# A change to a kernel

A Trainium2 kernel in Tile. Each change is traced through the code before it is run; then its result is given, and at the end why.

## The inputs

From the reference program:

~~~python
kernel_name = 'mk_conv_preact_d1_conv_nchw128_9bf02f'
def setup_inputs(seed: int = 0):
    np.random.seed(seed)
    _w = jnp.asarray
    def _rec_inputs():
        import jax
        import jax.numpy as jnp
        _gk = jax.random.key(seed)
        x = -0.000296 + 1 * jax.random.normal(jax.random.fold_in(_gk, 1), (160, 128, 32, 32), jnp.float32)
        return x
    x = _rec_inputs()
    def _L0_conv_setup():
        import jax, jax.numpy as jnp
        import numpy as np
        N = 5
        IN_CH = 128
        OUT_CH = 128
        K = 3
        STRIDE = 1
        PAD = 1
        RES_DENOS = (3.0, 5.0)
        def _ste_floor(v):
            return v + jax.lax.stop_gradient(jnp.floor(v) - v)
        key = jax.random.key(seed)
        kx, ku = jax.random.split(key)
        D = IN_CH * OUT_CH * K * K
        x = jax.random.normal(kx, (160, IN_CH, 32, 32), dtype=jnp.float32)
        U = jax.random.normal(ku, (N, D), dtype=jnp.float32) * jnp.sqrt(2.0 / D).astype(jnp.float32)
        return {'x': x, 'U': U}
    _L0_conv_all = _L0_conv_setup()
    _L0_conv_in = {k: v for k, v in _L0_conv_all.items() if k in ('U', )}
    del _L0_conv_all
    return {
        "x": x,
        "L0_conv_U": _L0_conv_in["U"],
    }
~~~

## The kernel

This version passes the check below.

~~~python
from contextlib import ExitStack
import concourse.bass as bass
import concourse.tile as tile
from concourse import bass_isa, mybir
from concourse._compat import with_exitstack
from concourse.masks import make_identity
F32 = mybir.dt.float32
I32 = mybir.dt.int32
MM = mybir.dt.float16
ALU = mybir.AluOpType
AX = mybir.AxisListType
PSUM = bass.MemoryType.PSUM
N_SETS = 5
GROUP = 4
TAPS = 9
EPS = 1e-5
NB = 4
SCALE = 512.0
WIDEST = 128.0
ROUND = 12582912.0
class Steps:
    def __init__(self, nc, pool, us):
        self.nc = nc
        P = nc.NUM_PARTITIONS
        def col(tag, dt=F32):
            return pool.tile([P, 1], dt, tag=tag, name=tag)
        ext = pool.tile([P, 2, N_SETS], F32, tag="ext", name="ext")
        for n in range(N_SETS):
            nc.vector.tensor_reduce(ext[:, 0, n : n + 1], us[n], AX.X, ALU.max)
            nc.vector.tensor_reduce(ext[:, 1, n : n + 1], us[n], AX.X, ALU.min, negate=True)
        ext1 = pool.tile([P, 2], F32, tag="ext1", name="ext1")
        nc.vector.tensor_reduce(ext1, ext, AX.X, ALU.max)
        extg = pool.tile([P, 2], F32, tag="extg", name="extg")
        nc.gpsimd.partition_all_reduce(extg, ext1, P, bass_isa.ReduceOp.max)
        def divide_exact(tag, a, m):
            q0, rem, q1 = col(tag + "q0"), col(tag + "rem"), col(tag)
            nc.vector.tensor_scalar_mul(q0, a, 1.0 / m)
            nc.vector.scalar_tensor_tensor(rem, q0, -(m - 1.0), a, ALU.mult, ALU.add)
            nc.vector.tensor_sub(rem, rem, q0)
            nc.vector.scalar_tensor_tensor(q1, rem, 1.0 / m, q0, ALU.mult, ALU.add)
            return q1
        def parts(tag, s):
            r, nr, hi, lo = col(tag + "r"), col(tag + "nr"), col(tag + "hi"), col(tag + "lo")
            nc.vector.reciprocal(r, s)
            nc.vector.tensor_scalar_mul(nr, r, -1.0)
            nc.vector.tensor_single_scalar(
                hi.bitcast(I32), s.bitcast(I32), -4096, op=ALU.bitwise_and
            )
            nc.vector.tensor_sub(lo, s, hi)
            return r, nr, hi, lo
        span = col("span")
        nc.vector.tensor_add(span, extg[:, 0:1], extg[:, 1:2])
        self.s1 = divide_exact("s1", span, 3.0)
        self.s2 = divide_exact("s2", self.s1, 5.0)
        self.parts1 = parts("s1", self.s1)
        self.parts2 = parts("s2", self.s2)
        self.s2z = col("s2z")
        nc.vector.tensor_scalar_mul(self.s2z, self.s2, 1.0 / SCALE)
        big, far = col("big"), col("far")
        self.far = col("fari", I32)
        nc.vector.tensor_reduce(big, extg, AX.X, ALU.max)
        nc.vector.scalar_tensor_tensor(far, span, WIDEST, big, ALU.mult, ALU.is_lt)
        nc.vector.tensor_copy(self.far, far)
    def floor_div(self, k, v, n, t, parts):
        nc = self.nc
        r, nr, hi, lo = parts
        nc.vector.tensor_scalar(n, v, r, ROUND, ALU.mult, ALU.add)
        nc.vector.tensor_scalar_add(n, n, -ROUND)
        nc.vector.scalar_tensor_tensor(t, n, hi, v, ALU.mult, ALU.subtract)
        nc.vector.scalar_tensor_tensor(t, n, lo, t, ALU.mult, ALU.add)
        nc.vector.scalar_tensor_tensor(t, t, nr, n, ALU.mult, ALU.add)
        nc.vector.tensor_tensor(t, t, n, ALU.is_lt)
        nc.vector.tensor_sub(k, n, t)
    def quantise(self, pool, un, n):
        nc = self.nc
        FW = un.shape[1]
        nn, tt, k1, k2, v1 = (
            pool.tile([nc.NUM_PARTITIONS, FW], F32, tag=tag, name=f"{tag}_{n}")
            for tag in ("nn", "tt", "k1", "k2", "v1")
        )
        self.floor_div(k1, un, nn, tt, self.parts1)
        nc.vector.tensor_scalar_mul(v1, k1, self.s1)
        nc.vector.tensor_sub(un, un, v1)
        self.floor_div(k2, un, nn, tt, self.parts2)
        return k1, k2, v1
def group_mean_matrix(nc, pool):
    P = nc.NUM_PARTITIONS
    gavg = pool.tile([P, P // GROUP, GROUP], F32, tag="gavg", name="gavg")
    nc.gpsimd.memset(gavg, 1.0 / GROUP)
    nc.gpsimd.affine_select(
        out=gavg, in_=gavg, compare_op=ALU.is_ge, fill=0.0, base=0,
        pattern=[[-GROUP, P // GROUP], [0, GROUP]], channel_multiplier=1,
    )
    nc.gpsimd.affine_select(
        out=gavg, in_=gavg, compare_op=ALU.is_ge, fill=0.0, base=GROUP - 1,
        pattern=[[GROUP, P // GROUP], [0, GROUP]], channel_multiplier=-1,
    )
    return gavg.rearrange("p g k -> p (g k)")
def group_statistics(nc, small, psum, gavg, mhalf, images, scale, name):
    P = nc.NUM_PARTITIONS
    nb = len(images)
    half = images[0].shape[1] // 2
    mv = small.tile([P, nb, 2], F32, tag="mv", name=f"mv{name}")
    for j, image in enumerate(images):
        st = small.tile([P, 2, 6], F32, tag="st", name=f"st{name}_{j}")
        for h in range(2):
            nc.vector.bn_stats(st[:, h, :], image[:, h * half : (h + 1) * half])
        nc.vector.bn_aggr(mv[:, j, :], st)
    pg = psum.tile([P, 2, nb], F32, tag="pg", name=f"pg{name}")
    nc.tensor.matmul(pg[:, 0, :], gavg, mv[:, :, 0], start=True, stop=True)
    gm = small.tile([P, nb], F32, tag="gm", name=f"gm{name}")
    nc.vector.tensor_copy(gm, pg[:, 0, :])
    dv = small.tile([P, nb], F32, tag="dv", name=f"dv{name}")
    nc.vector.tensor_sub(dv, mv[:, :, 0], gm)
    nc.vector.tensor_mul(dv, dv, dv)
    nc.vector.tensor_add(dv, dv, mv[:, :, 1])
    nc.tensor.matmul(pg[:, 1, :], gavg, dv, start=True, stop=True)
    ve = small.tile([P, nb], F32, tag="ve", name=f"ve{name}")
    nc.vector.tensor_scalar_add(ve, pg[:, 1, :], EPS)
    rstd = small.tile([P, nb], F32, tag="rstd", name=f"rstd{name}")
    nc.gpsimd.tensor_tensor(rstd, ve, mhalf, ALU.pow)
    if scale != 1.0:
        nc.vector.tensor_scalar_mul(rstd, rstd, scale)
    return gm, rstd
def general_path(tc, keep, steps, x, u, out):
    nc = tc.nc
    IMGS, C, H, W = x.shape
    P = nc.NUM_PARTITIONS
    FW = C * TAPS
    xv = x.rearrange("(b n) c h w -> n c b (h w)", n=N_SETS)
    ov = out.rearrange("(b n) c h w -> n c b (h w)", n=N_SETS)
    uv = u.rearrange("n (o f) -> n o f", o=C)
    far = nc.values_load(steps.far[0:1, 0:1], min_val=0, max_val=1)
    with tc.If(far > 0), ExitStack() as ctx:
        one = ctx.enter_context(tc.tile_pool(name="g_one", bufs=1))
        psum = ctx.enter_context(tc.tile_pool(name="g_psum", bufs=1, space=PSUM))
        ident = one.tile([P, P], F32, tag="ident", name="g_ident")
        make_identity(nc, ident)
        gavg = group_mean_matrix(nc, one)
        mhalf = one.tile([P, 1], F32, tag="mhalf", name="g_mhalf")
        nc.gpsimd.memset(mhalf, -0.5)
        pad = one.tile([P, H + 2, W + 2], F32, tag="pad", name="g_pad")
        nc.gpsimd.memset(pad, 0.0)
        for n in range(N_SETS):
            un = one.tile([P, FW], F32, tag="u", name=f"g_u{n}")
            nc.sync.dma_start(un, uv[n])
            k1, k2, v1 = steps.quantise(one, un, f"g{n}")
            nc.vector.scalar_tensor_tensor(k2, k2, steps.s2, v1, ALU.mult, ALU.add)
            wt = one.tile([P, TAPS, C], F32, tag="wt", name=f"g_wt{n}")
            w3 = k2.rearrange("o (i k) -> o i k", k=TAPS)
            for k in range(TAPS):
                pt = psum.tile([P, C], F32, tag="pt", name=f"g_pt{n}_{k}")
                nc.tensor.transpose(pt, w3[:, :, k], ident)
                nc.scalar.copy(wt[:, k, :], pt)
            with tc.For_i(0, IMGS // N_SETS, 1) as b:
                xt = one.tile([P, H * W], F32, tag="xt", name=f"g_xt{n}")
                nc.sync.dma_start(xt, xv[n, :, bass.ds(b, 1), :])
                gm, rstd = group_statistics(
                    nc, one, psum, gavg, mhalf, [xt], 1.0, f"g{n}"
                )
                nc.vector.tensor_scalar(
                    pad[:, 1 : H + 1, 1 : W + 1],
                    xt.rearrange("p (h w) -> p h w", w=W),
                    gm, rstd, ALU.subtract, ALU.mult,
                )
                pc = psum.tile([P, 2, H * W // 2], F32, tag="pc", name=f"g_pc{n}")
                for tap in range(TAPS):
                    kh, kw = divmod(tap, 3)
                    for h in range(2):
                        r0 = h * (H // 2) + kh
                        nc.tensor.matmul(
                            pc[:, h, :].rearrange("p (h w) -> p h w", w=W),
                            wt[:, tap, :],
                            pad[:, r0 : r0 + H // 2, kw : kw + W],
                            start=(tap == 0),
                            stop=(tap == TAPS - 1),
                        )
                xh = xt.rearrange("p (h f) -> p h f", h=2)
                nc.vector.tensor_add(xh, xh, pc)
                nc.sync.dma_start(ov[n, :, bass.ds(b, 1), :], xt)
def main_path(tc, keep, x, u, out):
    nc = tc.nc
    IMGS, C, H, W = x.shape
    P = nc.NUM_PARTITIONS
    assert C == P and H * W == 1024
    PIX = H * W
    HALF = PIX // 2
    HROWS = H // 2
    FW = C * TAPS
    n_chunks = IMGS // (N_SETS * NB)
    xv = x.rearrange("(b n) c h w -> n c b (h w)", n=N_SETS)
    ov = out.rearrange("(b n) c h w -> n c b (h w)", n=N_SETS)
    uv = u.rearrange("n (o f) -> n o f", o=C)
    ctx = ExitStack()
    const = ctx.enter_context(tc.tile_pool(name="const", bufs=1))
    qpool = ctx.enter_context(tc.tile_pool(name="quant", bufs=1))
    xpool = ctx.enter_context(tc.tile_pool(name="x", bufs=4))
    zpool = ctx.enter_context(tc.tile_pool(name="z", bufs=2))
    small = ctx.enter_context(tc.tile_pool(name="small", bufs=3))
    ps_conv = ctx.enter_context(tc.tile_pool(name="ps_conv", bufs=3, space=PSUM))
    ps_stat = ctx.enter_context(tc.tile_pool(name="ps_stat", bufs=1, space=PSUM))
    ps_tr = ctx.enter_context(tc.tile_pool(name="ps_tr", bufs=1, space=PSUM))
    us = []
    for n in range(N_SETS):
        un = const.tile([P, FW], F32, tag=f"u{n}", name=f"u{n}")
        nc.scalar.dma_start(un, uv[n])
        us.append(un)
    ident = const.tile([P, P], F32, tag="ident", name="ident")
    make_identity(nc, ident)
    gavg = group_mean_matrix(nc, const)
    mhalf = const.tile([P, NB], F32, tag="mhalf", name="mhalf")
    nc.gpsimd.memset(mhalf, -0.5)
    parts_pool = ctx.enter_context(tc.tile_pool(name="parts", bufs=6))
    steps = Steps(nc, keep, us)
    def make_weights(n):
        k1, k2, _ = steps.quantise(qpool, us[n], n)
        nc.vector.scalar_tensor_tensor(k2, k1, 5.0, k2, ALU.mult, ALU.add)
        wt = const.tile([P, TAPS, C], MM, tag=f"wt{n}", name=f"wt{n}")
        k3 = k2.rearrange("o (i k) -> o i k", k=TAPS)
        for t0 in range(0, TAPS, 4):
            cnt = min(4, TAPS - t0)
            pt = ps_tr.tile([P, 4, C], F32, tag="pt", name=f"pt{n}_{t0}")
            for k in range(cnt):
                nc.tensor.transpose(pt[:, k, :], k3[:, :, t0 + k], ident)
            nc.scalar.copy(wt[:, t0 : t0 + cnt, :], pt[:, :cnt, :])
        return wt
    def load(g):
        n, c = divmod(g, n_chunks)
        xt = xpool.tile([P, NB, PIX], F32, tag="xt", name=f"xt{g}")
        nc.sync.dma_start(xt, xv[n, :, c * NB : (c + 1) * NB, :])
        return xt
    def statistics(g, xt):
        images = [xt[:, j, :] for j in range(NB)]
        return group_statistics(nc, small, ps_stat, gavg, mhalf, images, SCALE, g)
    def split(g, j, xt, gm, rstd):
        z = zpool.tile([P, PIX], F32, tag="z", name=f"z{g}_{j}")
        nc.vector.tensor_scalar(
            z, xt[:, j, :], gm[:, j : j + 1], rstd[:, j : j + 1], ALU.subtract, ALU.mult
        )
        hi = parts_pool.tile([P, H, W], MM, tag="hi", name=f"hi{g}_{j}")
        lo = parts_pool.tile([P, H, W], MM, tag="lo", name=f"lo{g}_{j}")
        hi_flat, lo_flat = (t.rearrange("p h w -> p (h w)") for t in (hi, lo))
        nc.scalar.copy(hi_flat, z)
        nc.vector.tensor_sub(lo_flat, z, hi_flat)
        return hi, lo
    tap_order = [4, 0, 1, 2, 3, 5, 6, 7, 8]
    def conv(g, j, xt, wt, pair):
        pc = ps_conv.tile([P, 2, HALF], F32, tag="pc", name=f"pc{g}_{j}")
        for tap in tap_order:
            dh, dw = tap // 3 - 1, tap % 3 - 1
            c0, c1 = max(0, -dw), W - max(0, dw)
            for part in range(2):
                for h in range(2):
                    r0 = max(h * HROWS, -dh)
                    r1 = min((h + 1) * HROWS, H - dh)
                    nc.tensor.matmul(
                        pc[:, h, :].rearrange("p (h w) -> p h w", w=W)[
                            :, r0 - h * HROWS : r1 - h * HROWS, c0:c1
                        ],
                        wt[:, tap, :],
                        pair[part][:, r0 + dh : r1 + dh, c0 + dw : c1 + dw],
                        start=(tap == tap_order[0] and part == 0),
                        stop=(tap == tap_order[-1] and part == 1),
                    )
        xj = xt[:, j, :].rearrange("p (h f) -> p h f", h=2)
        nc.vector.scalar_tensor_tensor(xj, pc, steps.s2z, xj, ALU.mult, ALU.add)
    total = N_SETS * n_chunks
    ahead = 3
    xts = {g: load(g) for g in range(min(ahead, total))}
    wts = {0: make_weights(0)}
    norm = statistics(0, xts[0])
    pairs = [split(0, j, xts[0], *norm) for j in range(2)]
    for g in range(total):
        n, c = divmod(g, n_chunks)
        xt = xts.pop(g)
        for j in range(NB):
            if j == 1 and g + 1 < total:
                norm_next = statistics(g + 1, xts[g + 1])
            if j < 2:
                pairs.append(split(g, j + 2, xt, *norm))
            elif g + 1 < total:
                pairs.append(split(g + 1, j - 2, xts[g + 1], *norm_next))
            conv(g, j, xt, wts[n], pairs.pop(0))
            if j == 0 and g + ahead < total:
                xts[g + ahead] = load(g + ahead)
            if j == 2 and c == 1 and n + 1 < N_SETS:
                wts[n + 1] = make_weights(n + 1)
        if g + 1 < total:
            norm = norm_next
        nc.scalar.dma_start(ov[n, :, c * NB : (c + 1) * NB, :], xt)
    ctx.close()
    return steps
@with_exitstack
def preact_conv_kernel(
    ctx: ExitStack,
    tc: tile.TileContext,
    x: bass.AP,
    u: bass.AP,
    out: bass.AP,
):
    keep = ctx.enter_context(tc.tile_pool(name="keep", bufs=1))
    steps = main_path(tc, keep, x, u, out)
    general_path(tc, keep, steps, x, u, out)
_INS = ["x", "L0_conv_U"]
_OUTS = [((160, 128, 32, 32), "float32")]
def kernel(**inputs):
    import numpy as _np
    import concourse.bacc as _bacc
    import concourse.tile as _tile
    from concourse import mybir as _mybir
    from concourse.bass_utils import run_bass_kernel_spmd as _run
    nc = _bacc.Bacc("TRN2", target_bir_lowering=False, num_devices=1)
    arrays, args = {}, []
    for name in _INS:
        a = _np.ascontiguousarray(inputs[name])
        arrays[f"in_{name}_dram"] = a
        args.append(nc.dram_tensor(f"in_{name}_dram", a.shape, _mybir.dt.from_np(a.dtype), kind="ExternalInput").ap())
    for i, (shape, dtype) in enumerate(_OUTS):
        dt = _mybir.dt.from_np(_np.dtype(dtype))
        args.append(nc.dram_tensor(f"out_{i}_dram", shape, dt, kind="ExternalOutput").ap())
    with _tile.TileContext(nc) as tc:
        preact_conv_kernel(tc, *args)
    r = _run(nc, [arrays], core_ids=[0])
    got = tuple(r.results[0][f"out_{i}_dram"] for i in range(len(_OUTS)))
    return got[0]
~~~

## The check

Each version is built for the chip and then run in the instruction-level simulator with its race detector on. The run must end, and the outputs must be finite and agree with the reference within bounds. A version can fail by a data race, a semaphore race, a deadlock, NaN or inf, wrong values, a read of memory that it has not written, or a refusal by the build. The simulator fills memory that was never written with NaN and refuses most reads of bytes that still belong to an earlier tile. Tile gives a tile its slot at its first write; tiles of one tag take their slots in the order in which the code first writes them, while other ready work may be reordered; a deadlock over slots is found when the kernel is built. The race detector takes semaphore waits and drains, with what follows from them, as order. Queue order serves between TensorE's matmuls and transposes, except in the row-tile case below; on another engine it does not order a compute instruction's write after an earlier compute instruction's read, whatever the distance. It also counts as data races, when nothing orders them, two engines on one PSUM bank and 32-partition quadrant, reads included; two matmuls from different row tiles of one tiling mode into one bank and quadrant; and two Pool instructions in which different Q7 cores both read or both write the same 16 partitions, the cores being counted from each operand's start partition. A wait on an engine's compute instruction covers its earlier compute instructions. Most reads of SBUF or PSUM bytes last written under another tensor's name are refused, padding included.

## Change 1, to the kernel above

~~~diff
--- before.py
+++ after.py
@@ -1,37 +1,35 @@
 from contextlib import ExitStack
 import concourse.bass as bass
 import concourse.tile as tile
-from concourse import bass_isa, mybir
+from concourse import mybir
 from concourse._compat import with_exitstack
 from concourse.masks import make_identity
 F32 = mybir.dt.float32
 I32 = mybir.dt.int32
 MM = mybir.dt.float16
 ALU = mybir.AluOpType
+ACTF = mybir.ActivationFunctionType
 AX = mybir.AxisListType
 PSUM = bass.MemoryType.PSUM
 N_SETS = 5
 GROUP = 4
 TAPS = 9
+ROW = 3
 EPS = 1e-5
 NB = 4
 SCALE = 512.0
 WIDEST = 128.0
 ROUND = 12582912.0
 class Steps:
-    def __init__(self, nc, pool, us):
+    def __init__(self, nc, pool):
         self.nc = nc
-        P = nc.NUM_PARTITIONS
-        def col(tag, dt=F32):
-            return pool.tile([P, 1], dt, tag=tag, name=tag)
-        ext = pool.tile([P, 2, N_SETS], F32, tag="ext", name="ext")
-        for n in range(N_SETS):
-            nc.vector.tensor_reduce(ext[:, 0, n : n + 1], us[n], AX.X, ALU.max)
-            nc.vector.tensor_reduce(ext[:, 1, n : n + 1], us[n], AX.X, ALU.min, negate=True)
-        ext1 = pool.tile([P, 2], F32, tag="ext1", name="ext1")
-        nc.vector.tensor_reduce(ext1, ext, AX.X, ALU.max)
-        extg = pool.tile([P, 2], F32, tag="extg", name="extg")
-        nc.gpsimd.partition_all_reduce(extg, ext1, P, bass_isa.ReduceOp.max)
+        self.pool = pool
+        self.s2z = self.col("s2z")
+        self.far = self.col("fari", I32)
+    def col(self, tag, dt=F32):
+        return self.pool.tile([self.nc.NUM_PARTITIONS, 1], dt, tag=tag, name=tag)
+    def from_range(self, extg):
+        nc, col = self.nc, self.col
         def divide_exact(tag, a, m):
             q0, rem, q1 = col(tag + "q0"), col(tag + "rem"), col(tag)
             nc.vector.tensor_scalar_mul(q0, a, 1.0 / m)
@@ -51,38 +49,38 @@
         span = col("span")
         nc.vector.tensor_add(span, extg[:, 0:1], extg[:, 1:2])
         self.s1 = divide_exact("s1", span, 3.0)
+        self.parts1 = parts("s1", self.s1)
         self.s2 = divide_exact("s2", self.s1, 5.0)
-        self.parts1 = parts("s1", self.s1)
         self.parts2 = parts("s2", self.s2)
-        self.s2z = col("s2z")
         nc.vector.tensor_scalar_mul(self.s2z, self.s2, 1.0 / SCALE)
         big, far = col("big"), col("far")
-        self.far = col("fari", I32)
         nc.vector.tensor_reduce(big, extg, AX.X, ALU.max)
         nc.vector.scalar_tensor_tensor(far, span, WIDEST, big, ALU.mult, ALU.is_lt)
         nc.vector.tensor_copy(self.far, far)
     def floor_div(self, k, v, n, t, parts):
         nc = self.nc
         r, nr, hi, lo = parts
-        nc.vector.tensor_scalar(n, v, r, ROUND, ALU.mult, ALU.add)
-        nc.vector.tensor_scalar_add(n, n, -ROUND)
-        nc.vector.scalar_tensor_tensor(t, n, hi, v, ALU.mult, ALU.subtract)
-        nc.vector.scalar_tensor_tensor(t, n, lo, t, ALU.mult, ALU.add)
-        nc.vector.scalar_tensor_tensor(t, t, nr, n, ALU.mult, ALU.add)
-        nc.vector.tensor_tensor(t, t, n, ALU.is_lt)
-        nc.vector.tensor_sub(k, n, t)
-    def quantise(self, pool, un, n):
+        yield nc.vector.tensor_scalar(n, v, r, ROUND, ALU.mult, ALU.add)
+        yield nc.vector.tensor_scalar_add(n, n, -ROUND)
+        yield nc.vector.scalar_tensor_tensor(t, n, hi, v, ALU.mult, ALU.subtract)
+        yield nc.vector.scalar_tensor_tensor(t, n, lo, t, ALU.mult, ALU.add)
+        yield nc.vector.scalar_tensor_tensor(t, t, nr, n, ALU.mult, ALU.add)
+        yield nc.vector.tensor_tensor(t, t, n, ALU.is_lt)
+        yield nc.vector.tensor_sub(k, n, t)
+    def quantise(self, pool, un, name, combine):
         nc = self.nc
-        FW = un.shape[1]
-        nn, tt, k1, k2, v1 = (
-            pool.tile([nc.NUM_PARTITIONS, FW], F32, tag=tag, name=f"{tag}_{n}")
-            for tag in ("nn", "tt", "k1", "k2", "v1")
-        )
-        self.floor_div(k1, un, nn, tt, self.parts1)
-        nc.vector.tensor_scalar_mul(v1, k1, self.s1)
-        nc.vector.tensor_sub(un, un, v1)
-        self.floor_div(k2, un, nn, tt, self.parts2)
-        return k1, k2, v1
+        nn, tt, k1, k2, v1, rest = (
+            pool.tile(list(un.shape), F32, tag=tag, name=f"{tag}_{name}")
+            for tag in ("nn", "tt", "k1", "k2", "v1", "rest")
+        )
+        yield from self.floor_div(k1, un, nn, tt, self.parts1)
+        yield nc.vector.tensor_scalar_mul(v1, k1, self.s1)
+        yield nc.vector.tensor_sub(rest, un, v1)
+        yield from self.floor_div(k2, rest, nn, tt, self.parts2)
+        yield combine(k1, k2, v1)
+def run(steps):
+    for _ in steps:
+        pass
 def group_mean_matrix(nc, pool):
     P = nc.NUM_PARTITIONS
     gavg = pool.tile([P, P // GROUP, GROUP], F32, tag="gavg", name="gavg")
@@ -96,40 +94,55 @@
         pattern=[[GROUP, P // GROUP], [0, GROUP]], channel_multiplier=-1,
     )
     return gavg.rearrange("p g k -> p (g k)")
-def group_statistics(nc, small, psum, gavg, mhalf, images, scale, name):
-    P = nc.NUM_PARTITIONS
-    nb = len(images)
-    half = images[0].shape[1] // 2
-    mv = small.tile([P, nb, 2], F32, tag="mv", name=f"mv{name}")
-    for j, image in enumerate(images):
-        st = small.tile([P, 2, 6], F32, tag="st", name=f"st{name}_{j}")
+class Statistics:
+    def __init__(self, nc, small, psum, gavg, mhalf, nb, scale, name):
+        self.nc, self.small, self.psum, self.gavg, self.mhalf = nc, small, psum, gavg, mhalf
+        self.nb, self.scale, self.name = nb, scale, name
+        self.mv = self.tile("mv", [nb, 2])
+    def tile(self, tag, shape):
+        return self.small.tile(
+            [self.nc.NUM_PARTITIONS, *shape], F32, tag=tag, name=f"{tag}{self.name}"
+        )
+    def image(self, j, image):
+        half = image.shape[1] // 2
+        st = self.small.tile(
+            [self.nc.NUM_PARTITIONS, 2, 6], F32, tag="st", name=f"st{self.name}_{j}"
+        )
         for h in range(2):
-            nc.vector.bn_stats(st[:, h, :], image[:, h * half : (h + 1) * half])
-        nc.vector.bn_aggr(mv[:, j, :], st)
-    pg = psum.tile([P, 2, nb], F32, tag="pg", name=f"pg{name}")
-    nc.tensor.matmul(pg[:, 0, :], gavg, mv[:, :, 0], start=True, stop=True)
-    gm = small.tile([P, nb], F32, tag="gm", name=f"gm{name}")
-    nc.vector.tensor_copy(gm, pg[:, 0, :])
-    dv = small.tile([P, nb], F32, tag="dv", name=f"dv{name}")
-    nc.vector.tensor_sub(dv, mv[:, :, 0], gm)
-    nc.vector.tensor_mul(dv, dv, dv)
-    nc.vector.tensor_add(dv, dv, mv[:, :, 1])
-    nc.tensor.matmul(pg[:, 1, :], gavg, dv, start=True, stop=True)
-    ve = small.tile([P, nb], F32, tag="ve", name=f"ve{name}")
-    nc.vector.tensor_scalar_add(ve, pg[:, 1, :], EPS)
-    rstd = small.tile([P, nb], F32, tag="rstd", name=f"rstd{name}")
-    nc.gpsimd.tensor_tensor(rstd, ve, mhalf, ALU.pow)
-    if scale != 1.0:
-        nc.vector.tensor_scalar_mul(rstd, rstd, scale)
-    return gm, rstd
+            self.nc.vector.bn_stats(st[:, h, :], image[:, h * half : (h + 1) * half])
+        self.nc.vector.bn_aggr(self.mv[:, j, :], st)
+    def means(self):
+        self.pg = self.psum.tile(
+            [self.nc.NUM_PARTITIONS, 2, self.nb], F32, tag="pg", name=f"pg{self.name}"
+        )
+        self.nc.tensor.matmul(
+            self.pg[:, 0, :], self.gavg, self.mv[:, :, 0], start=True, stop=True
+        )
+    def deviations(self):
+        nc, mv = self.nc, self.mv
+        self.gm = self.tile("gm", [self.nb])
+        nc.vector.tensor_copy(self.gm, self.pg[:, 0, :])
+        self.dv = self.tile("dv", [self.nb])
+        nc.vector.tensor_sub(self.dv, mv[:, :, 0], self.gm)
+        nc.vector.tensor_mul(self.dv, self.dv, self.dv)
+        nc.vector.tensor_add(self.dv, self.dv, mv[:, :, 1])
+    def variances(self):
+        self.nc.tensor.matmul(self.pg[:, 1, :], self.gavg, self.dv, start=True, stop=True)
+    def scales(self):
+        nc = self.nc
+        ve = self.tile("ve", [self.nb])
+        nc.vector.tensor_scalar_add(ve, self.pg[:, 1, :], EPS)
+        self.rstd = self.tile("rstd", [self.nb])
+        nc.gpsimd.tensor_tensor(self.rstd, ve, self.mhalf[:, : self.nb], ALU.pow)
+        if self.scale != 1.0:
+            nc.gpsimd.tensor_scalar_mul(self.rstd, self.rstd, self.scale)
 def general_path(tc, keep, steps, x, u, out):
     nc = tc.nc
     IMGS, C, H, W = x.shape
     P = nc.NUM_PARTITIONS
-    FW = C * TAPS
     xv = x.rearrange("(b n) c h w -> n c b (h w)", n=N_SETS)
     ov = out.rearrange("(b n) c h w -> n c b (h w)", n=N_SETS)
-    uv = u.rearrange("n (o f) -> n o f", o=C)
+    uv = u.rearrange("n (o i k) -> n o i k", o=C, k=TAPS)
     far = nc.values_load(steps.far[0:1, 0:1], min_val=0, max_val=1)
     with tc.If(far > 0), ExitStack() as ctx:
         one = ctx.enter_context(tc.tile_pool(name="g_one", bufs=1))
@@ -142,26 +155,32 @@
         pad = one.tile([P, H + 2, W + 2], F32, tag="pad", name="g_pad")
         nc.gpsimd.memset(pad, 0.0)
         for n in range(N_SETS):
-            un = one.tile([P, FW], F32, tag="u", name=f"g_u{n}")
+            un = one.tile([P, C, TAPS], F32, tag="u", name=f"g_u{n}")
             nc.sync.dma_start(un, uv[n])
-            k1, k2, v1 = steps.quantise(one, un, f"g{n}")
-            nc.vector.scalar_tensor_tensor(k2, k2, steps.s2, v1, ALU.mult, ALU.add)
+            wn = one.tile([P, C, TAPS], F32, tag="w", name=f"g_w{n}")
+            def combine(k1, k2, v1, wn=wn):
+                return nc.vector.scalar_tensor_tensor(
+                    wn, k2, steps.s2, v1, ALU.mult, ALU.add
+                )
+            run(steps.quantise(one, un, f"g{n}", combine))
             wt = one.tile([P, TAPS, C], F32, tag="wt", name=f"g_wt{n}")
-            w3 = k2.rearrange("o (i k) -> o i k", k=TAPS)
             for k in range(TAPS):
                 pt = psum.tile([P, C], F32, tag="pt", name=f"g_pt{n}_{k}")
-                nc.tensor.transpose(pt, w3[:, :, k], ident)
+                nc.tensor.transpose(pt, wn[:, :, k], ident)
                 nc.scalar.copy(wt[:, k, :], pt)
             with tc.For_i(0, IMGS // N_SETS, 1) as b:
                 xt = one.tile([P, H * W], F32, tag="xt", name=f"g_xt{n}")
                 nc.sync.dma_start(xt, xv[n, :, bass.ds(b, 1), :])
-                gm, rstd = group_statistics(
-                    nc, one, psum, gavg, mhalf, [xt], 1.0, f"g{n}"
-                )
+                stats = Statistics(nc, one, psum, gavg, mhalf, 1, 1.0, f"g{n}")
+                stats.image(0, xt)
+                stats.means()
+                stats.deviations()
+                stats.variances()
+                stats.scales()
                 nc.vector.tensor_scalar(
                     pad[:, 1 : H + 1, 1 : W + 1],
                     xt.rearrange("p (h w) -> p h w", w=W),
-                    gm, rstd, ALU.subtract, ALU.mult,
+                    stats.gm, stats.rstd, ALU.subtract, ALU.mult,
                 )
                 pc = psum.tile([P, 2, H * W // 2], F32, tag="pc", name=f"g_pc{n}")
                 for tap in range(TAPS):
@@ -178,118 +197,274 @@
                 xh = xt.rearrange("p (h f) -> p h f", h=2)
                 nc.vector.tensor_add(xh, xh, pc)
                 nc.sync.dma_start(ov[n, :, bass.ds(b, 1), :], xt)
-def main_path(tc, keep, x, u, out):
-    nc = tc.nc
-    IMGS, C, H, W = x.shape
-    P = nc.NUM_PARTITIONS
-    assert C == P and H * W == 1024
-    PIX = H * W
-    HALF = PIX // 2
-    HROWS = H // 2
-    FW = C * TAPS
-    n_chunks = IMGS // (N_SETS * NB)
-    xv = x.rearrange("(b n) c h w -> n c b (h w)", n=N_SETS)
-    ov = out.rearrange("(b n) c h w -> n c b (h w)", n=N_SETS)
-    uv = u.rearrange("n (o f) -> n o f", o=C)
-    ctx = ExitStack()
-    const = ctx.enter_context(tc.tile_pool(name="const", bufs=1))
-    qpool = ctx.enter_context(tc.tile_pool(name="quant", bufs=1))
-    xpool = ctx.enter_context(tc.tile_pool(name="x", bufs=4))
-    zpool = ctx.enter_context(tc.tile_pool(name="z", bufs=2))
-    small = ctx.enter_context(tc.tile_pool(name="small", bufs=3))
-    ps_conv = ctx.enter_context(tc.tile_pool(name="ps_conv", bufs=3, space=PSUM))
-    ps_stat = ctx.enter_context(tc.tile_pool(name="ps_stat", bufs=1, space=PSUM))
-    ps_tr = ctx.enter_context(tc.tile_pool(name="ps_tr", bufs=1, space=PSUM))
-    us = []
-    for n in range(N_SETS):
-        un = const.tile([P, FW], F32, tag=f"u{n}", name=f"u{n}")
-        nc.scalar.dma_start(un, uv[n])
-        us.append(un)
-    ident = const.tile([P, P], F32, tag="ident", name="ident")
-    make_identity(nc, ident)
-    gavg = group_mean_matrix(nc, const)
-    mhalf = const.tile([P, NB], F32, tag="mhalf", name="mhalf")
-    nc.gpsimd.memset(mhalf, -0.5)
-    parts_pool = ctx.enter_context(tc.tile_pool(name="parts", bufs=6))
-    steps = Steps(nc, keep, us)
-    def make_weights(n):
-        k1, k2, _ = steps.quantise(qpool, us[n], n)
-        nc.vector.scalar_tensor_tensor(k2, k1, 5.0, k2, ALU.mult, ALU.add)
-        wt = const.tile([P, TAPS, C], MM, tag=f"wt{n}", name=f"wt{n}")
-        k3 = k2.rearrange("o (i k) -> o i k", k=TAPS)
-        for t0 in range(0, TAPS, 4):
-            cnt = min(4, TAPS - t0)
-            pt = ps_tr.tile([P, 4, C], F32, tag="pt", name=f"pt{n}_{t0}")
-            for k in range(cnt):
-                nc.tensor.transpose(pt[:, k, :], k3[:, :, t0 + k], ident)
-            nc.scalar.copy(wt[:, t0 : t0 + cnt, :], pt[:, :cnt, :])
-        return wt
-    def load(g):
-        n, c = divmod(g, n_chunks)
-        xt = xpool.tile([P, NB, PIX], F32, tag="xt", name=f"xt{g}")
-        nc.sync.dma_start(xt, xv[n, :, c * NB : (c + 1) * NB, :])
-        return xt
-    def statistics(g, xt):
-        images = [xt[:, j, :] for j in range(NB)]
-        return group_statistics(nc, small, ps_stat, gavg, mhalf, images, SCALE, g)
-    def split(g, j, xt, gm, rstd):
-        z = zpool.tile([P, PIX], F32, tag="z", name=f"z{g}_{j}")
+class Main:
+    LEAD = 2
+    STAT_LEAD = 12
+    LOAD_LEAD = 16
+    FIRST = 3
+    ROWS = ((4, 3, 5), (1, 0, 2), (7, 6, 8))
+    def __init__(self, tc, ctx, keep, x, u, out):
+        nc = self.nc = tc.nc
+        self.imgs, C, self.H, self.W = x.shape
+        P = self.P = nc.NUM_PARTITIONS
+        assert C == P and self.H * self.W == 1024
+        self.per_set = self.imgs // N_SETS
+        self.xv = x.rearrange("(b n) c h w -> n c b (h w)", n=N_SETS)
+        self.ov = out.rearrange("(b n) c h w -> n c b (h w)", n=N_SETS)
+        self.uv = u.rearrange("n (o i k) -> n o i k", o=C, k=TAPS)
+        def pool(name, bufs, **kw):
+            return ctx.enter_context(tc.tile_pool(name=name, bufs=bufs, **kw))
+        self.const = pool("const", 1)
+        self.qpool = pool("quant", 2)
+        self.xpool = pool("x", 7)
+        self.zpool = pool("z", 3)
+        self.parts = pool("parts", 6)
+        self.small = pool("small", 3)
+        self.st_small = pool("st_small", 4)
+        self.ps_conv = pool("ps_conv", 3, space=PSUM)
+        self.ps_stat = pool("ps_stat", 1, space=PSUM)
+        self.ps_tr = pool("ps_tr", 1, space=PSUM)
+        self.steps = Steps(nc, keep)
+        self.chunks, self.pairs, self.pcs, self.wts = {}, {}, {}, {}
+        cuts = [0, 2, 4, 8, 12, *range(16, self.imgs + 1, 8)]
+        self.groups = [range(a, b) for a, b in zip(cuts, cuts[1:])]
+        self.group_of = {i: k for k, g in enumerate(self.groups) for i in g}
+        self.stats = {}
+    def place(self, i):
+        return divmod(i, self.per_set)
+    def load(self, c, single=False):
+        xt = self.xpool.tile([self.P, NB, 1024], F32, tag="xt", name=f"xt{c}")
+        self.chunks[c] = xt
+        n, b = self.place(c * NB)
+        if not single:
+            self.nc.sync.dma_start(xt, self.xv[n, :, b : b + NB, :])
+            return
+        for j in range(NB):
+            self.nc.sync.dma_start(xt[:, j, :], self.xv[n, :, b + j, :])
+    def image(self, i):
+        return self.chunks[i // NB][:, i % NB, :]
+    def weight_range(self, us):
+        nc, P = self.nc, self.P
+        ext = self.const.tile([P, 2, N_SETS], F32, tag="ext", name="ext")
+        for n in range(N_SETS):
+            nc.vector.tensor_reduce(ext[:, 0, n : n + 1], us[n], AX.XY, ALU.max)
+            nc.vector.tensor_reduce(
+                ext[:, 1, n : n + 1], us[n], AX.XY, ALU.min, negate=True
+            )
+        ext1 = self.const.tile([P, 2], F32, tag="ext1", name="ext1")
+        nc.vector.tensor_reduce(ext1, ext, AX.X, ALU.max)
+        return ext1
+    def over_partitions(self, ext1, ident):
+        nc, P = self.nc, self.P
+        rows = self.ps_stat.tile([1, 2, P], F32, tag="rows", name="rows")
+        for k in range(2):
+            nc.tensor.transpose(rows[:, k, :], ext1[:, k : k + 1], ident)
+        yield
+        top = self.const.tile([1, 2], F32, tag="top", name="top")
+        nc.vector.tensor_reduce(top, rows, AX.X, ALU.max)
+        ones = self.const.tile([1, P], F32, tag="ones", name="ones")
+        nc.vector.memset(ones, 1.0)
+        spread = self.ps_stat.tile([P, 2], F32, tag="rows", name="spread")
+        nc.tensor.matmul(spread, ones, top, start=True, stop=True)
+        yield
+        extg = self.const.tile([P, 2], F32, tag="extg", name="extg")
+        nc.vector.tensor_copy(extg, spread)
+        self.steps.from_range(extg)
+    def make_row(self, n, row):
+        nc, P = self.nc, self.P
+        m = self.qpool.tile([P, P, ROW], MM, tag="m", name=f"m{n}_{row}")
+        def combine(k1, k2, v1):
+            return nc.vector.scalar_tensor_tensor(m, k1, 5.0, k2, ALU.mult, ALU.add)
+        un = self.us[n][:, :, ROW * row : ROW * row + ROW]
+        yield from self.steps.quantise(self.qpool, un, f"{n}_{row}", combine)
+        pt = self.ps_tr.tile([P, ROW, P], MM, tag="pt", name=f"pt{n}_{row}")
+        for k in range(ROW):
+            nc.tensor.transpose(pt[:, k, :], m[:, :, k], self.ident)
+        wt = self.const.tile([P, ROW, P], MM, tag=f"wt{n}_{row}", name=f"wt{n}_{row}")
+        nc.scalar.copy(wt, pt)
+        self.wts[n, row] = wt
+    def measure(self, i):
+        k = self.group_of[i]
+        g = self.groups[k]
+        if i == g.start:
+            self.stats[k] = Statistics(
+                self.nc, self.small, self.ps_stat, self.gavg, self.mhalf, len(g), SCALE, k
+            )
+        self.stats[k].image(i - g.start, self.image(i))
+    def normalise(self, i):
+        nc = self.nc
+        st = self.stats[self.group_of[i]]
+        j = i - self.groups[self.group_of[i]].start
+        z = self.zpool.tile([self.P, 1024], F32, tag="z", name=f"z{i}")
         nc.vector.tensor_scalar(
-            z, xt[:, j, :], gm[:, j : j + 1], rstd[:, j : j + 1], ALU.subtract, ALU.mult
-        )
-        hi = parts_pool.tile([P, H, W], MM, tag="hi", name=f"hi{g}_{j}")
-        lo = parts_pool.tile([P, H, W], MM, tag="lo", name=f"lo{g}_{j}")
+            z, self.image(i), st.gm[:, j : j + 1], st.rstd[:, j : j + 1],
+            ALU.subtract, ALU.mult,
+        )
+        hi, lo = (
+            self.parts.tile([self.P, self.H, self.W], MM, tag=t, name=f"{t}{i}")
+            for t in ("hi", "lo")
+        )
+        nc.scalar.copy(hi.rearrange("p h w -> p (h w)"), z)
+        self.pairs[i] = (hi, lo, z)
+    def remainder(self, i):
+        hi, lo, z = self.pairs[i]
         hi_flat, lo_flat = (t.rearrange("p h w -> p (h w)") for t in (hi, lo))
-        nc.scalar.copy(hi_flat, z)
-        nc.vector.tensor_sub(lo_flat, z, hi_flat)
-        return hi, lo
-    tap_order = [4, 0, 1, 2, 3, 5, 6, 7, 8]
-    def conv(g, j, xt, wt, pair):
-        pc = ps_conv.tile([P, 2, HALF], F32, tag="pc", name=f"pc{g}_{j}")
-        for tap in tap_order:
+        self.nc.vector.tensor_sub(lo_flat, z, hi_flat)
+    def conv(self, i, row, halves=(0, 1)):
+        nc, H, W = self.nc, self.H, self.W
+        n, _ = self.place(i)
+        if i not in self.pcs:
+            self.pcs[i] = self.ps_conv.tile([self.P, 2, 512], F32, tag="pc", name=f"pc{i}")
+        pc = self.pcs[i].rearrange("p a (h w) -> p a h w", w=W)
+        first, final = self.ROWS[0][0], self.ROWS[-1][-1]
+        for tap in self.ROWS[row]:
             dh, dw = tap // 3 - 1, tap % 3 - 1
             c0, c1 = max(0, -dw), W - max(0, dw)
             for part in range(2):
+                for h in halves:
+                    top = h * (H // 2)
+                    r0, r1 = max(top, -dh), min(top + H // 2, H - dh)
+                    nc.tensor.matmul(
+                        pc[:, h, r0 - top : r1 - top, c0:c1],
+                        self.wts[n, tap // ROW][:, tap % ROW, :],
+                        self.pairs[i][part][:, r0 + dh : r1 + dh, c0 + dw : c1 + dw],
+                        start=(tap == first and part == 0),
+                        stop=(tap == final and part == 1),
+                    )
+    def residual(self, i):
+        pc = self.pcs.pop(i)
+        del self.pairs[i]
+        n, b = self.place(i)
+        xj = self.image(i).rearrange("p (h f) -> p h f", h=2)
+        halves = [slice(0, 1), slice(1, 2)] if i == self.imgs - 1 else [slice(0, 2)]
+        for h in halves:
+            self.nc.vector.scalar_tensor_tensor(
+                xj[:, h], pc[:, h], self.steps.s2z, xj[:, h], ALU.mult, ALU.add
+            )
+            if i >= self.imgs - NB:
+                to = self.ov[n, :, b, :].rearrange("p (h f) -> p h f", h=2)
+                self.nc.scalar.dma_start(to[:, h], xj[:, h])
+        if i < self.imgs - NB and i % NB == NB - 1:
+            self.nc.scalar.dma_start(
+                self.ov[n, :, b - NB + 1 : b + 1, :], self.chunks[i // NB]
+            )
+    def run(self):
+        nc, P = self.nc, self.P
+        self.us = []
+        for n in range(N_SETS):
+            un = self.const.tile([P, P, TAPS], F32, tag=f"u{n}", name=f"u{n}")
+            (nc.sync, nc.scalar)[n % 2].dma_start(un, self.uv[n])
+            self.us.append(un)
+        self.load(0, single=True)
+        self.load(1)
+        self.load(2)
+        warm = self.const.tile([P, 1], F32, tag="warm", name="warm")
+        nc.vector.memset(warm, 0.0)
+        nc.scalar.copy(warm, warm)
+        ident = self.const.tile([P, P], F32, tag="ident", name="ident")
+        make_identity(nc, ident)
+        self.ident = self.const.tile([P, P], MM, tag="ident16", name="ident16")
+        nc.gpsimd.tensor_copy(self.ident, ident)
+        self.gavg = group_mean_matrix(nc, self.const)
+        self.mhalf = self.const.tile([P, 8], F32, tag="mhalf", name="mhalf")
+        nc.gpsimd.memset(self.mhalf, -0.5)
+        ext1 = self.weight_range(self.us)
+        over = self.over_partitions(ext1, ident)
+        next(over)
+        self.measure(0)
+        next(over)
+        self.measure(1)
+        self.stats[0].means()
+        run(over)
+        row = self.make_row(0, 1)
+        def take(steps, count):
+            for _ in range(count):
+                next(steps, None)
+        take(row, 2)
+        self.stats[0].deviations()
+        self.stats[0].variances()
+        take(row, 2)
+        self.stats[0].scales()
+        take(row, 6)
+        self.normalise(0)
+        take(row, 2)
+        self.normalise(1)
+        run(row)
+        self.remainder(0)
+        self.remainder(1)
+        self.conv(0, 0)
+        self.conv(1, 0)
+        row = self.make_row(0, 0)
+        self.measure(2)
+        self.measure(3)
+        self.stats[1].means()
+        take(row, 2)
+        self.stats[1].deviations()
+        self.stats[1].variances()
+        take(row, 4)
+        self.stats[1].scales()
+        take(row, 4)
+        self.normalise(2)
+        take(row, 3)
+        self.remainder(2)
+        run(row)
+        self.conv(2, 0)
+        for i in range(self.FIRST):
+            self.conv(i, 1)
+        row = self.make_row(0, 2)
+        take(row, 8)
+        self.normalise(3)
+        take(row, 3)
+        self.remainder(3)
+        run(row)
+        for i in range(4, 8):
+            self.measure(i)
+        ready, measured, loaded, later = [self.stats[2]], 8, 3, None
+        middle = []
+        for i in range(self.imgs):
+            n, b = self.place(i)
+            final = i == self.imgs - 1
+            for st in ready:
+                st.means()
+            for st in middle:
+                st.variances()
+            if self.FIRST + 1 <= i + self.LEAD < self.imgs:
+                self.normalise(i + self.LEAD)
+            if i < self.FIRST:
+                self.conv(i, 2)
+            elif not final:
+                for r in range(len(self.ROWS)):
+                    self.conv(i, r)
+            else:
                 for h in range(2):
-                    r0 = max(h * HROWS, -dh)
-                    r1 = min((h + 1) * HROWS, H - dh)
-                    nc.tensor.matmul(
-                        pc[:, h, :].rearrange("p (h w) -> p h w", w=W)[
-                            :, r0 - h * HROWS : r1 - h * HROWS, c0:c1
-                        ],
-                        wt[:, tap, :],
-                        pair[part][:, r0 + dh : r1 + dh, c0 + dw : c1 + dw],
-                        start=(tap == tap_order[0] and part == 0),
-                        stop=(tap == tap_order[-1] and part == 1),
-                    )
-        xj = xt[:, j, :].rearrange("p (h f) -> p h f", h=2)
-        nc.vector.scalar_tensor_tensor(xj, pc, steps.s2z, xj, ALU.mult, ALU.add)
-    total = N_SETS * n_chunks
-    ahead = 3
-    xts = {g: load(g) for g in range(min(ahead, total))}
-    wts = {0: make_weights(0)}
-    norm = statistics(0, xts[0])
-    pairs = [split(0, j, xts[0], *norm) for j in range(2)]
-    for g in range(total):
-        n, c = divmod(g, n_chunks)
-        xt = xts.pop(g)
-        for j in range(NB):
-            if j == 1 and g + 1 < total:
-                norm_next = statistics(g + 1, xts[g + 1])
-            if j < 2:
-                pairs.append(split(g, j + 2, xt, *norm))
-            elif g + 1 < total:
-                pairs.append(split(g + 1, j - 2, xts[g + 1], *norm_next))
-            conv(g, j, xt, wts[n], pairs.pop(0))
-            if j == 0 and g + ahead < total:
-                xts[g + ahead] = load(g + ahead)
-            if j == 2 and c == 1 and n + 1 < N_SETS:
-                wts[n + 1] = make_weights(n + 1)
-        if g + 1 < total:
-            norm = norm_next
-        nc.scalar.dma_start(ov[n, :, c * NB : (c + 1) * NB, :], xt)
-    ctx.close()
-    return steps
+                    for r in range(len(self.ROWS)):
+                        self.conv(i, r, (h,))
+            if i > 0:
+                self.residual(i - 1)
+            if self.FIRST + 1 <= i + self.LEAD < self.imgs:
+                self.remainder(i + self.LEAD)
+            for st in middle:
+                st.scales()
+            for st in ready:
+                st.deviations()
+            middle, ready = ready, []
+            ahead = i + 9 if i < 8 else min(2 * i + 2, i + self.STAT_LEAD + 1)
+            while measured < min(self.imgs, ahead):
+                self.measure(measured)
+                k = self.group_of[measured]
+                measured += 1
+                if measured == self.groups[k].stop:
+                    ready.append(self.stats[k])
+            if b == self.per_set * 3 // 8 and n + 1 < N_SETS:
+                later = (s for row in (1, 0, 2) for s in self.make_row(n + 1, row))
+            if later is not None:
+                take(later, 4)
+                if b == self.per_set - 1:
+                    run(later)
+            while loaded * NB < min(self.imgs, i + self.LOAD_LEAD):
+                self.load(loaded)
+                loaded += 1
+        self.residual(self.imgs - 1)
 @with_exitstack
 def preact_conv_kernel(
     ctx: ExitStack,
@@ -299,8 +474,10 @@
     out: bass.AP,
 ):
     keep = ctx.enter_context(tc.tile_pool(name="keep", bufs=1))
-    steps = main_path(tc, keep, x, u, out)
-    general_path(tc, keep, steps, x, u, out)
+    with ExitStack() as main_ctx, tc.manual_schedule():
+        main = Main(tc, main_ctx, keep, x, u, out)
+        main.run()
+    general_path(tc, keep, main.steps, x, u, out)
 _INS = ["x", "L0_conv_U"]
 _OUTS = [((160, 128, 32, 32), "float32")]
 def kernel(**inputs):
~~~

### Trace

1. The diff, in its order.
- Imports and constants: `bass_isa` goes, `ROW = 3` and an unused `ACTF` arrive.
- `Steps`: `s2z` and `fari` come first, the range arithmetic moves to `from_range(extg)`, and `partition_all_reduce` is dropped.
- `floor_div` and `quantise` become generators. A new tag `rest` replaces the in-place write of `un`, and `combine` writes the result.
- `Statistics` splits the old function into five calls. The `rstd` scaling moves to `nc.gpsimd`.
- `general_path`: `u` is viewed as `[P, C, TAPS]`, and there is a new tile `w`.
- `Main`: pools `quant` 2, `x` 7, `z` 3, `parts` 6, `small` 3, `st_small` 4, `ps_conv` 3, `ps_stat` 1, `ps_tr` 1. Weights are made per row of three taps in fp16, `over_partitions` uses PSUM tag `rows`, and the loop runs per image.
- `preact_conv_kernel`: the main part runs under `tc.manual_schedule()`.

2. SBUF, per partition.
- `u0..u4` take 5 x 4608 = 23040, and the 15 tiles `wt{n}_{row}` take 15 x 768 = 11520.
- `ident`, `ident16` and `gavg` take 512 + 256 + 512 = 1280.
- `quant` takes 2 x (6 x 1536 + 768) = 19968, `x` 7 x 16384 = 114688, `z` 3 x 4096 = 12288, `parts` 6 x 2 x 2048 = 24576.
- Together that is 207360.
- Small tiles padded to 32 bytes: `small` has mv 64, gm, dv, ve, rstd 32 each and st 64, so 256 x 3 = 768. The constants ext 64, ext1, top, extg, warm, mhalf 32 each and ones 512 make 736. `keep` holds 19 columns, 608.
- The total is 209472. The Trainium skill's page on SBUF gives about 208 KiB usable after the descriptor scratch, so about 3,300 bytes are left. `st_small` has no tile. SBUF fits.

3. New operands on their engines. `nc.gpsimd.tensor_scalar_mul(self.rstd, ...)` and `nc.gpsimd.tensor_tensor(self.rstd, ve, ...)` touch SBUF only. `ve` is made by the vector engine from `pg`. The copy of `ident` into `ident16` is also SBUF to SBUF. `nc.tensor.transpose(pt[:, k, :], m[:, :, k], self.ident)` has fp16 input, fp16 identity and fp16 output `pt`, so each transpose keeps its input dtype. Its output run is 128 elements at byte offsets 0, 256, 512, even and 4-byte aligned. These operands are legal.

4. Are the fp16 weights exact? `m` holds `5*k1 + k2`, small integers, and SCALE is undone by `s2z`. `k1` is around 0 to 3 either side and `k2` is a small digit, provided the range is not far off centre. The far case goes to `general_path`. Exact in fp16.

5. Does the range reach every partition? `ext1[:, k:k+1]` is [128,1], and its transpose gives [1,128] in `rows[:, k, :]`. `tensor_reduce(top, rows, AX.X, max)` gives [1,2]. `ones` [1,128] against `top` [1,2] gives [128,2] in `spread`. Each value is multiplied by 1.0 in fp32 and nothing is added to it, so `extg` has the two maxima. `from_range` then writes `s1`, `parts1`, `s2`, `parts2`, `s2z` and `far` before `make_row` starts, because `run(over)` precedes `row = self.make_row(0, 1)`.

6. PSUM, bank by bank. The Trainium skill's page on PSUM gives 8 banks of 2 KiB per partition.
- `ps_conv`: `pc` is `[self.P, 2, 512]` in F32, 4096 bytes, two banks; `bufs` is 3, so 6 banks.
- `ps_tr`: `pt` is `[P, ROW, P]` in fp16, 768 bytes, padded to one bank; 1 bank.
- `ps_stat`, tag `pg`: `[P, 2, nb]`, at most 64 bytes, padded to one bank; 1 bank.
- `ps_stat`, tag `rows`: `[1, 2, P]` F32, 1024 bytes, and `spread` of 8 bytes under the same tag; 1 bank.
- The sum is 6 + 1 + 1 + 1 = 9.
The old code had `pc` 6, `pg` 1, `pt` 1, which is exactly 8, so there was no spare bank.

7. Could `rows` and `pg` share a slot? They are separate tags of one pool, and without `offset=` only tiles of the same tag share slots. All three PSUM pools are entered on the same `ctx` in `Main.__init__` and stay open until `main_ctx` closes, so no pool returns its banks before another needs them. Their use also overlaps: `next(over)` writes `spread`, `self.stats[0].means()` writes `pg`, and only then does `run(over)` read `spread`. Padding to a bank prevents `pg` and `rows` from fitting into one. The ninth bank is really asked for.

8. Remaining places, briefly.
- x slots: at image i, chunks are loaded while `loaded * NB < i + 16`. At i = 1 that allows `load(4)`, with chunks 0 to 4 live; at i = 9 it reaches chunk 6, with chunk 0 already stored. Seven slots cover this.
- Parts slots: at i = 2, `normalise(4)` writes the fifth pair. Image 6 reuses pair 0, whose last reader is `conv(0, 2)`, issued earlier.
- pc slots: images 0, 1 and 2 hold three. `conv(3, ...)` needs the slot of image 0, and `residual(0)` is issued at i = 1.
- Weights: `later` starts at b = 12, takes 4 steps per image, and is finished at b = 31 by `run(later)`. A row has 17 yields plus its tail, so all three rows are written before the next set's first `conv`.
- Statistics: image 4 is normalised at i = 2. Group 2 gets `means` at i = 0, `deviations` late at i = 0, `variances` and `scales` at i = 1. In time.

9. Forecast. Order, slots and values close as traced. The space count for PSUM does not: four tags want 9 banks where the chip has 8. It depends on no schedule and is met when pools are laid out, before anything runs. The build should refuse the kernel for lack of PSUM space.

Verdict before the run: the build refuses it (chance of passing: 5 in 100).

### Result

The version was refused by the build.

~~~text
ValueError: Not enough space for pool "ps_tr" with 2 kb per partition, max_allocated=0 in MemoryType.PSUM. There was 0 banks left
  Pool allocated at kernel.py:216
  line 499, in kernel: preact_conv_kernel(tc, *args)
~~~

## Trying a fix

Step 6 found this fault. The message's "0 banks left" at `ps_tr` is its ninth bank: `ps_conv` holds six and `ps_stat` two, one for `pg` and one for `rows`. A repair must drop one slot; `pt` is first written after `run(over)`, so `rows` and `spread` can use its slot.

~~~diff
--- before.py
+++ after.py
@@ -257,5 +257,5 @@
     def over_partitions(self, ext1, ident):
         nc, P = self.nc, self.P
-        rows = self.ps_stat.tile([1, 2, P], F32, tag="rows", name="rows")
+        rows = self.ps_tr.tile([1, 2, P], F32, tag="pt", name="rows")
         for k in range(2):
             nc.tensor.transpose(rows[:, k, :], ext1[:, k : k + 1], ident)
@@ -265,5 +265,5 @@
         ones = self.const.tile([1, P], F32, tag="ones", name="ones")
         nc.vector.memset(ones, 1.0)
-        spread = self.ps_stat.tile([P, 2], F32, tag="rows", name="spread")
+        spread = self.ps_tr.tile([P, 2], F32, tag="pt", name="spread")
         nc.tensor.matmul(spread, ones, top, start=True, stop=True)
         yield
~~~

The count becomes 6 + 1 + 1 = 8 banks, and the `pt` slot of 1024 bytes still pads to one. `top` reads `rows` before `spread` is written, and `extg` copies `spread` before the first transpose of `make_row(0, 1)`, so each slot wait points backwards. `pg` keeps its own bank, so the early `means()` is untouched. The remaining risk is a fault in the manual schedule or the values that the refused build hid. Chance of passing: 82 in 100.

The patched version passed the check.

The run confirms that the main pools fit in 8 banks and that the schedule and values pass; the patched version was not run on a chip. The patch cures the fault and gives up no overlap: the first `pt` transposes already needed the weights computed from `extg`. Another place is the `pg` tag, but there `means()`, which writes `pg` before `spread` is read, would have to wait for that read.

## Why change 1 failed

The Trainium skill's page on PSUM gives a partition 8 banks of 2 KiB, and pools that are open together share them. Each PSUM tile is padded to whole banks, and each tag has its own `bufs` slots. Before the change the three tags asked for exactly 8, and the range was combined across partitions by `partition_all_reduce`, which took no PSUM tile.

On a chip. The build refuses this version, so no program exists and nothing reaches a chip.

The trace in hindsight. The trace's forecast was right. Step 6 decided it by its sum over four tags, and step 7 closed the sharing question.

Step 8 is false in "is finished at b = 31 by `run(later)`". A row has 17 yields, so three rows have 51. At 4 per image from b = 12 the generator ends at b = 24, and `run(later)` finds nothing left.

Step 4 rests on an estimate in "around 0 to 3 either side", without a bound from `WIDEST`.

The 209472 bytes of SBUF in step 2 recompute. The refusal settles the PSUM sum, but not the order, slots or values. The patched version keeps the same SBUF pools, `Statistics` calls, fp16 rows and per-image loop, so its pass settles those doubts for the check. The trace named no second fault, and the run showed none.

To carry over. When a change gives a full PSUM layout a new tile tag, a larger tile or more `bufs`, recount the banks: add up, over every tag of all pools open together, its `bufs` times the banks of its largest tile. Without `offset=`, a new tag costs at least one bank, however few bytes its tile holds.
